# A change to a kernel

A Trainium2 kernel in Tile for eight cores. Each change is traced through the code before it is run; then its result is given, and at the end why.

## The inputs

From the reference program:

~~~python
kernel_name = 'mk_conv_preact_d2_conv_nchw512_2547f3'
~~~

The reference program's inputs, by name, type and shape, before any split over the cores:

~~~text
x: bfloat16 [4, 512, 64, 64]
L0_conv_norm_g: bfloat16 [512]
L0_conv_norm_b: bfloat16 [512]
L0_conv_in_proj_w: bfloat16 [512, 128]
L0_conv_conv_w: bfloat16 [256, 4]
L0_conv_conv_b: bfloat16 [256]
L0_conv_x_proj_w: bfloat16 [40, 256]
L0_conv_dt_proj_w: bfloat16 [256, 8]
L0_conv_dt_proj_b: bfloat16 [256]
L0_conv_A_log: bfloat16 [256, 16]
L0_conv_D_param: bfloat16 [256]
L0_conv_out_proj_w: bfloat16 [128, 256]
L0_conv_proj_w: bfloat16 [512, 512]
L0_conv_proj_b: bfloat16 [512]
L0_conv_skip_scale: bfloat16 [1]
L1_conv_w_qkv: bfloat16 [1536, 512]
L1_conv_b_qkv: bfloat16 [1536]
L1_conv_w_out: bfloat16 [512, 512]
L1_conv_b_out: bfloat16 [512]
~~~

## The kernel

This version passes the check below.

~~~python
import concourse.bass as bass
from concourse import mybir
F32 = mybir.dt.float32
BF = mybir.dt.bfloat16
A = mybir.AluOpType
AF = mybir.ActivationFunctionType
AX = mybir.AxisListType
GROUPS = [list(range(8))]
NB, L, BLK, NBLK, CH, NCH, CT, NS = 4, 4096, 1024, 4, 2048, 2, 256, 16
TT = BLK // 128
WAIT = 6
VMUL = (2, 6)
EXPSET = "natural_log_exp_and_others"
def input_shard_spec():
    return {}
def kernel(tc, ins, outs):
    with tc.manual_schedule(engines={mybir.EngineType.Activation, mybir.EngineType.DVE, mybir.EngineType.Pool, mybir.EngineType.SP}):
        _kernel(tc, ins, outs)
def _kernel(tc, ins, outs):
    nc = tc.nc
    from contextlib import ExitStack
    with ExitStack() as es:
        wp = es.enter_context(tc.tile_pool(name="wp", bufs=1))
        sp = es.enter_context(tc.tile_pool(name="sp", bufs=1))
        pp = es.enter_context(tc.psum_pool(name="pp", bufs=1))
        _body(tc, nc, ins, outs[0], wp, sp, pp)
def _body(tc, nc, ins, out, wp, sp, pp):
    v, s, g, t, sy = nc.vector, nc.scalar, nc.gpsimd, nc.tensor, nc.sync
    xv = ins["x"][:, :, :, :].rearrange("b c h w -> b c (h w)")
    ov = out[:, :, :, :].rearrange("b c h w -> b c (h w)")
    pid = sy.partition_id()
    hoff = (pid & 1) * 128
    ooff = 128 - hoff
    def W(shape, name, dt=BF):
        return wp.tile(shape, dt, name=name)
    def S(shape, name, bufs=1, dt=BF, tag=None):
        return sp.tile(shape, dt, name=name, tag=tag or name, bufs=bufs)
    wide = [True]
    turn = [0, 0]
    RING = ("m", "hp", "la", "m", "hp", "lb")
    def bank(tag, shape=(128, 512), dt=F32):
        if wide[0]:
            turn[0] += 1
            tag = RING[turn[0] % len(RING)]
        return pp.tile(list(shape), dt, name=tag, tag=tag, bufs=1 if tag[0] == "l" else 2)
    def M():
        return bank("m")
    def MB():
        return bank("m", (128, 8, 128), BF)
    def LM(lane):
        return bank("l" + lane)
    def LMB(lane):
        return bank("l" + lane, (128, 8, 128), BF)
    def evict(dst, src, func=AF.Copy, bias=None):
        turn[1] += 1
        if wide[0] and turn[1] % 2:
            if func == AF.Relu:
                v.tensor_scalar(dst, src, 0.0, None, A.max)
            elif func == AF.Identity:
                v.tensor_scalar(dst, src, bias, None, A.add)
            else:
                v.tensor_copy(dst, src)
        elif func == AF.Identity:
            s.activation(dst, src, func, bias=bias)
        else:
            s.activation(dst, src, func)
    def tok_load(b, tag="xt", bufs=2):
        xt = S([128, 4, NCH, CT], "xt", bufs, tag=tag)
        for k in range(NCH):
            src = xv[b].rearrange("(ck p) l -> p ck l", p=128)
            sy.dma_start(out=xt[:, :, k, :], in_=src[:, :, bass.ds(pid * CT + k * CH, CT)])
        return xt
    xts = {0: tok_load(0)}
    busy, silu_now = [False], [False]
    def exp_set():
        while silu_now[0]:
            yield
    def exchange(stream, full, pairs, **how):
        full = full if isinstance(full, list) else [full]
        if stream != "a":
            yield 2
        while busy[0]:
            yield
        busy[0] = True
        with tc.collective(replica_groups=GROUPS, shared_outs=full, sems=1, stream=stream) as cc:
            yield
            inc = 0
            for dst, src in pairs:
                inc += cc.remote_dma_broadcast_einops(dst, src, remote_sem=cc.sems[0], exact_deps=True, **how)
            cc.wait_inc(cc.sems[0], inc, acquire=full)
        if stream == "o":
            yield 2
        busy[0] = False
    GATHER = dict(repeat="R p f -> S p R f")
    SCATTER = dict(rearrange="R p S i -> S p R i")
    def moments(my, st6):
        mv = S([128, 4, 2], "mv", 1, F32)
        for ck in range(4):
            v.bn_aggr(mv[:, ck, :], st6[:, ck].rearrange("p a b -> p (a b)"))
        sq = S([128, 4], "sq4", 1, F32)
        v.tensor_tensor(sq[:], mv[:, :, 0], mv[:, :, 0], A.mult)
        v.tensor_copy(my[:, :, 0], mv[:, :, 0])
        v.tensor_tensor(my[:, :, 1], sq[:], mv[:, :, 1], A.add)
    def group_affine(my, m, nm, lane):
        sg = S([128, 8, m * 8], "sg" + nm, 1, F32)
        yield from exchange(lane, sg[:], [(sg[:], my[:].rearrange("p m a b -> p (m a b)"))], **GATHER)
        if nm == "y" and wide[0]:
            after(sg[0:1, 0, 0:8], 16)
            for _ in range(18):
                t.matmul(warm[0][:], idn[:], x1s[NB - 1][:, 0:2, 1, :], start=True, stop=True, skip_group_check=True)
        yield WAIT
        yield "F"
        ps = LM(lane)
        for r in range(8):
            t.matmul(ps[:, 0 : m * 8], gm[:], sg[:, r, :], start=r == 0, stop=r == 7)
        yield
        gs = S([128, m, 4, 2], "gs" + nm, 1, F32)
        v.tensor_copy(gs[:], ps[:, 0 : m * 8].rearrange("p (m a b) -> p m a b", m=m, b=2))
        ab = S([128, m, 2, 4], "ab" + nm, 2 if nm == "y" else 1, F32)
        var = S([128, m, 4], "gv" + nm, 1, F32)
        v.tensor_tensor(var[:], gs[:, :, :, 0], gs[:, :, :, 0], A.mult)
        v.tensor_tensor(var[:], gs[:, :, :, 1], var[:], A.subtract)
        yield 1
        yield from exp_set()
        s.activation(var[:], var[:], AF.Ln, bias=eps5[:, 0:1])
        s.activation(ab[:, :, 0, :], var[:], AF.Exp, scale=-0.5)
        yield 4
        v.scalar_tensor_tensor(ab[:, :, 1, :], gs[:, :, :, 0], -1.0, ab[:, :, 0, :], A.mult, A.mult)
        return ab
    def tok_stats(my, xt3):
        st6 = S([128, 4, 1, 6], "st6", 1, F32)
        for ck in range(4):
            v.bn_stats(st6[:, ck, 0, :], xt3[:, ck, :])
        moments(my, st6)
    abx = {}
    def xstats():
        my = S([128, NB - 1, 4, 2], "my3", 1, F32)
        for b in range(1, NB):
            xt = tok_load(b, "a4", 1) if b > 1 else tok_load(b)
            xts.setdefault(b, xt) if b == 1 else None
            yield 2
            tok_stats(my[:, b - 1], xt[:].rearrange("p c k i -> p c (k i)"))
            yield
        ab = yield from group_affine(my, NB - 1, "x3", "a")
        for b in range(1, NB):
            abx[b] = ab[:, b - 1]
    xns, xncs = {}, {}
    def front(b):
        if b not in xts:
            xts[b] = tok_load(b)
            yield 2
        xt = xts[b]
        xt3 = xt[:].rearrange("p c k i -> p c (k i)")
        if b == 0:
            my = S([128, 1, 4, 2], "myx", 1, F32)
            tok_stats(my[:, 0], xt3)
            abx[0] = (yield from group_affine(my, 1, "x", "a"))[:, 0]
        ab = abx[b]
        xf = S([128, 4, 512], "xf", tag="a4")
        for ck in range(4):
            v.tensor_scalar(xf[:, ck, :], xt3[:, ck, :], ab[:, 0, ck : ck + 1], ab[:, 1, ck : ck + 1], A.mult, A.add)
        yield
        yield "F"
        pm = LM("a")
        for ck in range(4):
            t.matmul(pm[:], ones[:], xf[:, ck, :], start=ck == 0, stop=ck == 3)
        yield
        mb = S([128, 512], "mb")
        s.activation(mb[:], pm[:], AF.Copy)
        var = S([128, 512], "varx", 1, F32, tag="a2")
        s.activation(var[:], pm[:], AF.Square)
        xd = S([128, 4, 2, 512], "xd", 2)
        for ck in range(4):
            v.tensor_tensor(xd[:, ck, 1, :], xf[:, ck, :], xf[:, ck, :], A.mult)
        yield
        yield "F"
        pe = LM("a")
        for ck in range(4):
            t.matmul(pe[:], ones[:], xd[:, ck, 1, :], start=ck == 0, stop=ck == 3)
        v.tensor_tensor(xf[:], xf[:], mb[:].unsqueeze(1).broadcast_to([128, 4, 512]), A.subtract)
        yield
        v.tensor_tensor(var[:], pe[:], var[:], A.subtract)
        yield
        yield from exp_set()
        s.activation(var[:], var[:], AF.Ln, bias=eps5[:, 0:1])
        rs = S([128, 512], "rs", tag="mb")
        s.activation(rs[:], var[:], AF.Exp, scale=-0.5)
        yield 2
        v.tensor_tensor(xf[:], xf[:], rs[:].unsqueeze(1).broadcast_to([128, 4, 512]), A.mult)
        yield
        for ck in range(4):
            v.tensor_scalar(xd[:, ck, 0, :], xf[:, ck, :], ngf[:, ck : ck + 1], nbf[:, ck : ck + 1], A.mult, A.add)
        if b == 0:
            v.tensor_copy(xd[:, :, 1, :], xd[:, :, 0, :])
        else:
            yield
            s.activation(xd[:, :, 1, :], xd[:, :, 0, :], AF.Copy)
        xns[b] = xd
        yield
        xnc = S([128, 3 + L], "xnc", 2)
        v.memset(xnc[:, 0:3], 0.0)
        dst = xnc[:, 3 : 3 + L].rearrange("p (k r i) -> p k r i", k=NCH, r=8)
        src = xd[:].rearrange("p c d (k i) -> p k (c d) i", k=NCH)
        yield from exchange("a", xnc[:], [(dst[:, k], src[:, k]) for k in range(NCH)], **SCATTER)
        xncs[b] = xnc
        yield
    front0 = front(0)
    next(front0)
    def load(shape, name, src, dt=BF):
        tl = W(shape, name, dt)
        sy.dma_start(out=tl[:], in_=src)
        return tl
    def early_load(shape, name, tag, bufs, src):
        tl = S(shape, name, bufs, tag=tag)
        sy.dma_start(out=tl[:], in_=src)
        return tl
    inw = [
        early_load([128, 128], "inw0", "ht", 4, ins["L0_conv_in_proj_w"][bass.ds(hoff, 128), :]),
        early_load([128, 128], "inw1", "ht", 4, ins["L0_conv_in_proj_w"][bass.ds(ooff, 128), :]),
        early_load([128, 128], "inwz", "ht", 4, ins["L0_conv_in_proj_w"][bass.ds(hoff + 256, 128), :]),
    ]
    offs = [hoff, ooff]
    cw = [load([128, 4], f"cw{i}", ins["L0_conv_conv_w"][bass.ds(o, 128), :]) for i, o in enumerate(offs)]
    def col(name, key, off):
        return load([128, 1], name, ins[key][bass.ds(off, 128)].unsqueeze(1))
    cb = [col(f"cb{i}", "L0_conv_conv_b", o) for i, o in enumerate(offs)]
    xp = [early_load([40, 128], f"xp{i}", "ub", 7, ins["L0_conv_x_proj_w"][:, bass.ds(o, 128)]) for i, o in enumerate(offs)]
    dtw = load([128, 8], "dtw", ins["L0_conv_dt_proj_w"][bass.ds(hoff, 128), :])
    dtb = col("dtb", "L0_conv_dt_proj_b", hoff)
    alog = load([128, 16], "alog", ins["L0_conv_A_log"][bass.ds(hoff, 128), :])
    dpar = col("dpar", "L0_conv_D_param", hoff)
    def ch4(name, key):
        return load([128, 4], name, ins[key][:].rearrange("(k p) -> p k", p=128))
    ng = ch4("ng", "L0_conv_norm_g")
    nb = ch4("nb", "L0_conv_norm_b")
    pb = ch4("pb", "L0_conv_proj_b")
    bo = ch4("bo", "L1_conv_b_out")
    bv = load([128, 4], "bv", ins["L1_conv_b_qkv"][1024:1536].rearrange("(k p) -> p k", p=128))
    skb = load([128, 1], "skb", ins["L0_conv_skip_scale"][:].unsqueeze(0).broadcast_to([128, 1]))
    bqk = W([128, 1024], "bqk")
    g.memset(bqk[:], 0.0)
    sy.dma_start(out=bqk[0:1, :], in_=ins["L1_conv_b_qkv"][0:1024].unsqueeze(0))
    opw = early_load([128, 256], "opw", "jc", 1, ins["L0_conv_out_proj_w"][:, :])
    def load_rows(key, k0=0, n=4):
        src = ins[key][:, :].rearrange("(k p) c -> p k c", p=128)
        tl = S([128, n, 512], "stg", tag="jc")
        sy.dma_start(out=tl[:], in_=src[:, k0 : k0 + n, :])
        return tl
    s.preload_act_table_set(EXPSET)
    idn = W([128, 128], "idn")
    g.memset(idn[:], 1.0)
    g.affine_select(idn[:], idn[:], pattern=[[-1, 128]], compare_op=A.is_equal, fill=0.0, base=0, channel_multiplier=1)
    ones = W([128, 128], "ones")
    g.memset(ones[:], 1.0 / 512)
    e0 = W([128, 128], "e0")
    g.memset(e0[:], 0.0)
    g.memset(e0[0:1, :], 1.0)
    gm = W([128, 128], "gm", F32)
    g.memset(gm[:], 1.0 / 128)
    gmv = gm[:].rearrange("p (a b) -> p a b", b=16)
    g.affine_select(gmv, gmv, pattern=[[-16, 8], [0, 16]], compare_op=A.is_ge, fill=0.0, base=0, channel_multiplier=1)
    g.affine_select(gmv, gmv, pattern=[[16, 8], [0, 16]], compare_op=A.is_ge, fill=0.0, base=15, channel_multiplier=-1)
    eps5 = W([128, 1], "eps5", F32)
    g.memset(eps5[:], 1e-5)
    one1 = W([128, 1], "one1", F32)
    g.memset(one1[:], 1.0)
    mt = W([128, 4, 128], "mt")
    g.memset(mt[:], 0.0)
    def f32col(name, src, n=1):
        tl = W([128, n], name, F32)
        v.tensor_copy(tl[:], src[:])
        return tl
    cwf = [f32col(f"cwf{i}", cw[i], 4) for i in range(2)]
    cbf = [f32col(f"cbf{i}", cb[i]) for i in range(2)]
    dtbf = f32col("dtbf", dtb)
    ngf, nbf = f32col("ngf", ng, 4), f32col("nbf", nb, 4)
    bof, bvf = f32col("bof", bo, 4), f32col("bvf", bv, 4)
    an = W([128, 16], "an", F32)
    s.activation(an[:], alog[:], AF.Exp)
    v.tensor_scalar(an[:], an[:], -1.0, None, A.mult)
    ddiag = W([128, 128], "ddiag")
    v.tensor_scalar(ddiag[:], idn[:], dpar[:, 0:1], None, A.mult)
    sdiag = W([128, 128], "sdiag")
    v.tensor_scalar(sdiag[:], idn[:], skb[:, 0:1], None, A.mult)
    wx, wc, xpt = [], [], []
    for hf in range(2):
        ws = S([128, 4, 128], f"ws{hf}", tag="ja" if hf else "jb")
        for j in range(4):
            v.tensor_scalar(ws[:, j, :], inw[hf][:], cwf[hf][:, j : j + 1], None, A.mult)
        ps = MB()
        for j in range(4):
            t.transpose(ps[:, j, :], ws[:, j, :], idn[:])
        tl = W([128, 4, 128], f"wx{hf}")
        v.tensor_copy(tl[:], ps[:, 0:4, :])
        wx.append(tl)
    ps = MB()
    t.transpose(ps[:, 0, :], inw[2][:], idn[:])
    for hf in range(2):
        t.transpose(ps[:, 1 + hf, 0:40], xp[hf][:], idn[0:40, 0:40])
    t.transpose(ps[0:8, 3, :], dtw[:], idn[:])
    wz = W([128, 128], "wz")
    v.tensor_copy(wz[:], ps[:, 0, :])
    for hf in range(2):
        tl = W([128, 32], f"xpt{hf}")
        v.tensor_copy(tl[:], ps[:, 1 + hf, 8:40])
        xpt.append(tl)
    dtwt = W([8, 128], "dtwt")
    v.tensor_copy(dtwt[:], ps[0:8, 3, :])
    ps = M()
    for hf in range(2):
        t.matmul(ps[:, hf * 128 : hf * 128 + 128], xp[hf][0:8, :], dtwt[:], start=True, stop=True)
    for hf in range(2):
        tl = W([128, 128], f"wc{hf}")
        v.tensor_copy(tl[:], ps[:, hf * 128 : hf * 128 + 128])
        wc.append(tl)
    opt = W([128, 2, 128], "opt")
    prt = W([128, 4, 512], "prt")
    qkt = W([128, 4, 1536], "qkt")
    wot = W([128, 4, 512], "wot")
    pbias = W([128, 4], "pbias", F32)
    def weights_job():
        yield "F"
        ps = LMB("b")
        for h in range(2):
            t.transpose(ps[:, h, :], opw[:, h * 128 : h * 128 + 128], idn[:])
        yield
        s.activation(opt[:], ps[:, 0:2, :], AF.Copy)
        def flip(dst, src, r0, o0):
            yield "F"
            ps = LMB("b")
            for o in range(2):
                for ck in range(4):
                    t.transpose(ps[:, o * 4 + ck, :], src[:, r0 + o, ck * 128 : ck * 128 + 128], idn[:])
            yield
            s.activation(dst[:, :, o0 * 128 : o0 * 128 + 256].rearrange("p c (o f) -> p o c f", o=2), ps[:].rearrange("p (o c) f -> p o c f", o=2), AF.Copy)
        raw = S([128, 4, 512], "prraw", tag="ja")
        prw = load_rows("L0_conv_proj_w")
        for o2 in range(2):
            yield from flip(raw, prw, o2 * 2, o2 * 2)
        yield "F"
        psb = LM("b")
        for ot in range(4):
            for ck in range(4):
                t.matmul(psb[:, ot : ot + 1], raw[:, ck, ot * 128 : ot * 128 + 128], nb[:, ck : ck + 1], start=ck == 0, stop=ck == 3)
        yield 3
        v.tensor_tensor(pbias[:], psb[:, 0:4], pb[:], A.add)
        gt = S([128, 4, 512], "prg", tag="jb")
        for ck in range(4):
            v.tensor_scalar(gt[:, ck, :], raw[:, ck, :], ngf[:, ck : ck + 1], None, A.mult)
        yield
        yield "F"
        psw = LM("b")
        for ck in range(4):
            t.matmul(psw[:], ones[:], gt[:, ck, :], start=ck == 0, stop=ck == 3)
        yield
        for ck in range(4):
            v.tensor_tensor(prt[:, ck, :], gt[:, ck, :], psw[:], A.subtract)
        yield
        for o2 in range(6):
            if o2 % 2 == 0:
                qkw = load_rows("L1_conv_w_qkv", o2 * 2, 4)
            yield from flip(qkt, qkw, (o2 % 2) * 2, o2 * 2)
        wow = load_rows("L1_conv_w_out")
        wo2 = S([128, 4, 512], "wo2", tag="ja")
        for o in range(4):
            s.activation(wo2[:, o, :].rearrange("q (h d) -> q h d", h=8), wow[:, o, :].rearrange("q (d h) -> q h d", h=8), AF.Copy)
        yield
        for o2 in range(2):
            yield from flip(wot, wo2, o2 * 2, o2 * 2)
    preps, bds, ready = {}, {}, set()
    def prep(b, k):
        xnc = xncs[b]
        xc = [S([128, BLK], f"xc{i}", 2 - i) for i in range(2)]
        o = k * BLK
        def fill(lhs, rhs):
            out = []
            for q in range(2):
                ps = M()
                m = len(lhs)
                for j in range(m):
                    t.matmul(ps[:], lhs[j], rhs(j, q), start=j == 0, stop=j == m - 1)
                out.append(ps)
            return out
        def half(x, q):
            return x[:, q * 512 : q * 512 + 512]
        def conv(hf):
            return fill([wx[hf][:, j, :] for j in range(4)], lambda j, q: xnc[:, o + q * 512 + j : o + q * 512 + j + 512])
        def brows():
            out = []
            for q in range(2):
                pb_ = M()
                for hf in range(2):
                    t.matmul(pb_[0:16, :], xpt[hf][:, 0:16], half(xc[hf], q), start=hf == 0, stop=hf == 1)
                out.append(pb_)
            return out
        def bstore(ps):
            br = S([16, BLK], "br")
            for q in range(2):
                s.activation(half(br, q), ps[q][0:16, :], AF.Copy)
            bd = nc.dram_tensor(f"bd{b}_{k}", [16, BLK], BF)
            return lambda: (sy.dma_start(out=bd[:, :], in_=br[:]), bd)[1]
        early = (b, k) == (0, 0)
        yield "F"
        ps = conv(0)
        yield
        for q in range(2):
            s.activation(half(xc[0], q), ps[q][:], AF.Silu, bias=cbf[0][:, 0:1])
        yield "F"
        ps = conv(1)
        yield
        for q in range(2):
            s.activation(half(xc[1], q), ps[q][:], AF.Silu, bias=cbf[1][:, 0:1])
        if early:
            bds[b, k] = bstore(brows())()
        yield "F"
        ps = fill([wz[:]], lambda j, q: xnc[:, o + q * 512 + 3 : o + q * 512 + 515])
        yield
        zs = S([128, BLK], "zs", 2)
        for q in range(2):
            s.activation(half(zs, q), ps[q][:], AF.Silu)
        s.preload_act_table_set(EXPSET)
        if not early:
            yield "F"
            ps = brows()
            yield
            store = bstore(ps)
        yield "F"
        ps = fill([wc[0][:], wc[1][:]], lambda j, q: half(xc[j], q))
        yield
        if not early:
            bds[b, k] = store()
        dt = S([128, BLK], "dt", 2, F32)
        dtx = S([128, BLK], "dtx", 2)
        for q in range(2):
            s.activation(half(dt, q), ps[q][:], AF.Exp, bias=dtbf[:, 0:1])
        yield 3
        v.tensor_scalar(dt[:], dt[:], 1e13, None, A.min)
        yield 1
        s.activation(dt[:], dt[:], AF.Ln, bias=one1[:, 0:1])
        yield 3
        for q in range(2):
            v.scalar_tensor_tensor(half(dt, q), ps[q][:], dtbf[:, 0:1], half(dt, q), A.add, A.max)
            if early:
                v.tensor_tensor(half(dtx, q), half(dt, q), half(xc[0], q), A.mult)
        ct = S([128, NS, TT], "ct", 2)
        preps[b, k] = (xc[0], zs, dt, ct, dtx)
        yield "F"
        ps = M()
        for j in range(TT):
            for hf in range(2):
                t.matmul(ps[:, j * 16 : j * 16 + 16], xc[hf][:, j * 128 : j * 128 + 128], xpt[hf][:, 16:32], start=hf == 0, stop=hf == 1)
        yield
        s.activation(ct[:], ps[:, 0 : TT * 16].rearrange("p (j n) -> p n j", n=NS), AF.Copy)
        if not early:
            g.tensor_tensor(dtx[:], dt[:], xc[0][:], A.mult)
        ready.add((b, k))
        yield
    carry = [W([128, NS], f"carry{i}") for i in range(2)]
    hts, ubs, das, dgs, hs, ys, ygs = {}, {}, {}, {}, {}, {}, {}
    steps = [(b, k, n) for b in range(NB) for k in range(NBLK) for n in range(NS)]
    def do_exp(i):
        b, k, n = steps[i]
        da = S([128, BLK], "da", 7, F32)
        s.activation(da[:], preps[b, k][2][:], AF.Exp, scale=an[:, n : n + 1])
        das[i] = da
    def do_diag(i):
        b, k, n = steps[i]
        if n % 2:
            return
        ct = preps[b, k][3]
        dg = S([128, 2, TT, 128], "dg", 3)
        g.affine_select(
            dg[:].rearrange("p c j t -> p (c j) t"),
            ct[:, n : n + 2].rearrange("p c j -> p (c j)").unsqueeze(2).broadcast_to([128, 2 * TT, 128]),
            pattern=[[0, 2 * TT], [-1, 128]], compare_op=A.is_equal, fill=0.0, base=0, channel_multiplier=1)
        dgs[i], dgs[i + 1] = dg[:, 0], dg[:, 1]
    def do_bload(i):
        b, k, n = steps[i]
        ub = ubs[i] = S([128, BLK], "ub", 7)
        sy.dma_start(out=ub[:], in_=bds[b, k][n : n + 1, :].broadcast_to([128, BLK]))
    def do_bmul(i):
        b, k, n = steps[i]
        (v if n % 8 in VMUL else g).tensor_tensor(ubs[i][:], ubs[i][:], preps[b, k][4][:], A.mult)
    def do_scan(i):
        b, k, n = steps[i]
        da, u = das.pop(i), ubs.pop(i)
        cr = carry[(b * NBLK + k) % 2][:, n : n + 1]
        h = hs[i] = S([128, BLK], "h", 5)
        v.tensor_tensor_scan(h[:], da[:], u[:], cr if k > 0 else 0.0, A.mult, A.add)
    def do_carry(i):
        b, k, n = steps[i]
        h = hs.pop(i)
        if k < NBLK - 1:
            g.tensor_copy(carry[(b * NBLK + k + 1) % 2][:, n : n + 1], h[:, BLK - 1 : BLK])
    def do_tr(i):
        h = hs[i]
        hp = pp.tile([128, TT, 128], BF, name="hp", tag="hp", bufs=2)
        for j in range(TT):
            t.transpose(hp[:, j, :], h[:, j * 128 : j * 128 + 128], idn[:])
        ht = hts[i] = S([128, TT, 128], "ht", 4)
        s.activation(ht[:], hp[:], AF.Copy)
    def do_y(i):
        b, k, n = steps[i]
        xc, zs = preps[b, k][0], preps[b, k][1]
        if n == 0:
            ys[b, k] = [pp.tile([128, 512], F32, name="y", tag="y", bufs=2) for _ in range(2)]
            for q in range(2):
                t.matmul(ys[b, k][q][:], ddiag[:], xc[:, q * 512 : q * 512 + 512], start=True, stop=False, skip_group_check=True)
        y = ys[b, k]
        ht, dg = hts.pop(i), dgs.pop(i)
        for j in range(TT):
            t.matmul(y[j // 4][:, (j % 4) * 128 : (j % 4) * 128 + 128], ht[:, j, :], dg[:, j, :], start=False, stop=n == NS - 1, skip_group_check=True)
    def do_gate(b, k):
        y, zs = ys[b, k], preps[b, k][1]
        if k % 2 == 0:
            ygs[b, k // 2] = S([128, CH], "yg", 1)
        yg = ygs[b, k // 2]
        for q in range(2):
            o = (k % 2) * BLK + q * 512
            v.tensor_tensor(yg[:, o : o + 512], y[q][:], zs[:, q * 512 : q * 512 + 512], A.mult)
        if k % 2 == 1:
            lanea.add(post1(b, k // 2))
    x1s, st6s = {}, {}
    stores, step_now, warm = [], [0], []
    seen = {BF: nc.dram_tensor("seen", [2, 8], BF), F32: nc.dram_tensor("seenf", [2, 8], F32)}
    def after(src, m):
        sy.dma_start(out=seen[src.dtype][0:1, :], in_=src)
        for _ in range(min(m, len(stores))):
            _, fn, *args = stores.pop(0)
            fn(*args)
    def post1(b, k):
        ya = S([128, 8, CT], "ya", tag="a4")
        yield from exchange("a", ya[:], [(ya[:], ygs[b, k][:].rearrange("p (r i) -> p r i", r=8))], **SCATTER)
        if (b, k) == (NB - 1, NCH - 1):
            after(ya[0:1, 0, 0:8], 9)
        yield WAIT
        xd, xt = xns[b], xts[b]
        if k == 0:
            x1s[b] = S([128, 4, NCH, CT], "x1", 2)
            st6s[b] = S([128, 4, NCH, 6], "st6y", 2, F32)
        x1 = x1s[b]
        ym = S([128, 4, CT], "ym", tag="a2")
        for c2 in range(2):
            yield "F"
            ps = LM("a")
            for cc in range(2):
                c = c2 * 2 + cc
                o = ps[:, cc * CT : cc * CT + CT]
                for h in range(2):
                    t.matmul(o, opt[:, h, :], ya[:, c * 2 + h, :], start=h == 0, stop=False)
                t.matmul(o, sdiag[:], xd[:, c, 0, k * CT : k * CT + CT], start=False, stop=True)
            yield
            evict(ym[:, c2 * 2 : c2 * 2 + 2, :], ps[:].rearrange("p (a b) -> p a b", a=2))
        yield 3
        sq = S([128, 4, CT], "ysq", 1)
        v.tensor_tensor(sq[:], ym[:], ym[:], A.mult)
        yield
        yield "F"
        ps = LM("a")
        for z, src in enumerate((ym, sq)):
            for c in range(4):
                t.matmul(ps[:, z * CT : z * CT + CT], ones[:], src[:, c, :], start=c == 0, stop=c == 3)
        yield
        var = S([128, CT], "vary", 1, F32)
        s.activation(var[:], ps[:, 0:CT], AF.Square)
        yield 3
        v.tensor_tensor(var[:], ps[:, CT : 2 * CT], var[:], A.subtract)
        yield
        yield from exp_set()
        s.activation(var[:], var[:], AF.Ln, bias=eps5[:, 0:1])
        s.activation(var[:], var[:], AF.Exp, scale=-0.5)
        for o2 in range(2):
            yield "F"
            ps = LM("a")
            for oo in range(2):
                ot = o2 * 2 + oo
                for ck in range(4):
                    t.matmul(ps[:, oo * CT : oo * CT + CT], prt[:, ck, ot * 128 : ot * 128 + 128], ym[:, ck, :], start=ck == 0, stop=ck == 3)
            yield 3 - 2 * o2
            tm = S([128, 2, CT], "tm", 1, F32, tag="ysq")
            v.tensor_tensor(tm[:], ps[:].rearrange("p (a b) -> p a b", a=2), var[:].unsqueeze(1).broadcast_to([128, 2, CT]), A.mult)
            for oo in range(2):
                ot = o2 * 2 + oo
                v.scalar_tensor_tensor(x1[:, ot, k, :], tm[:, oo, :], pbias[:, ot : ot + 1], xt[:, ot, k, :], A.add, A.add)
                v.bn_stats(st6s[b][:, ot, k, :], x1[:, ot, k, :])
            yield
        if k == NCH - 1:
            laneb.add(post2(b))
            if b + 2 < NB:
                lanea.add(front(b + 2))
    def post2(b):
        x13 = x1s[b][:].rearrange("p c k i -> p c (k i)")
        my = S([128, 1, 4, 2], "myy", 1, F32)
        moments(my[:, 0], st6s[b])
        ab = (yield from group_affine(my, 1, "y", "b"))[:, 0]
        xg = S([128, 4, 512], "xg", tag="ja")
        for ck in range(4):
            v.tensor_scalar(xg[:, ck, :], x13[:, ck, :], ab[:, 0, ck : ck + 1], ab[:, 1, ck : ck + 1], A.mult, A.add)
        yield
        qk = S([128, 4, 1024], "qk", tag="jc")
        for tt in range(4):
            for hf in range(2):
                yield "F"
                ps = LM("b")
                for ck in range(4):
                    t.matmul(ps[:], xg[:, ck, tt * 128 : tt * 128 + 128], qkt[:, ck, hf * 512 : hf * 512 + 512], start=ck == 0, stop=False)
                t.matmul(ps[:], e0[:], bqk[:, hf * 512 : hf * 512 + 512], start=False, stop=True)
                yield
                evict(qk[:, tt, hf * 512 : hf * 512 + 512], ps[:], AF.Relu)
        yield "F"
        ps = LM("b")
        for p in range(4):
            for tt in range(4):
                t.matmul(ps[:, p * 128 : p * 128 + 128], qk[:, tt, p * 128 : p * 128 + 128], qk[:, tt, 512 + p * 128 : 512 + p * 128 + 128], start=tt == 0, stop=tt == 3)
        yield
        kq = S([128, 4, 64], "kq", 1)
        psv = ps[:].rearrange("p (a b) -> p a b", a=4)
        evict(kq[0:64], psv[0:64, :, 0:64])
        evict(kq[64:128], psv[64:128, :, 64:128])
        kg = S([128, 8, 256], "kg", tag="jc")
        yield from exchange("b", kg[:], [(kg[:], kq[:].rearrange("p a b -> p (a b)"))], **GATHER)
        vt = S([128, 4, 512], "vt", tag="jb")
        for p in range(4):
            yield "F"
            ps = LM("b")
            for ck in range(4):
                t.matmul(ps[:], qkt[:, ck, 1024 + p * 128 : 1024 + p * 128 + 128], xg[:, ck, :], start=ck == 0, stop=ck == 3)
            yield
            evict(vt[:, p, :], ps[:], AF.Identity, bvf[:, p : p + 1])
        yield WAIT - 4
        yield "F"
        ps = LM("b")
        for r in range(8):
            t.matmul(ps[:, 0:256], idn[:], kg[:, r, :], start=r == 0, stop=r == 7)
        yield 1
        psv = ps[:, 0:256].rearrange("p (a b) -> p a b", a=4)
        n4 = S([128, 4], "n4", 2, F32)
        v.reduce_sum(n4[:], psv, axis=AX.X)
        v.tensor_scalar(n4[:], n4[:], 1e-6, None, A.add)
        v.reciprocal(n4[:], n4[:])
        for hh in range(2):
            q = slice(hh * 64, hh * 64 + 64)
            v.tensor_tensor(mt[q, :, hh * 64 : hh * 64 + 64], psv[q], n4[q].unsqueeze(2).broadcast_to([64, 4, 64]), A.mult)
        yield
        gw = S([128, 4, 512], "gw", tag="jc")
        for p in range(4):
            yield "F"
            ps = LM("b")
            t.matmul(ps[:], mt[:, p, :], wot[:, p, :], start=True, stop=True)
            yield
            evict(gw[:, p, :], ps[:])
        fin = S([128, 4, 512], "fin", tag="ja")
        last = b == NB - 1
        m = 4 if last else 2
        def store(src, ot, k, h):
            dst = ov[b, ot * 128 + h * 64 : ot * 128 + h * 64 + 64, k * CH : (k + 1) * CH].rearrange("p (r i) -> p r i", r=8)
            sy.dma_start(out=dst, in_=src)
        for ot in range(4):
            yield "F"
            ps = LM("b")
            for p in range(4):
                t.matmul(ps[:], gw[:, p, ot * 128 : ot * 128 + 128], vt[:, p, :], start=p == 0, stop=False)
            t.matmul(ps[:], idn[:], x13[:, ot, :], start=False, stop=True)
            yield
            evict(fin[:, ot, :], ps[:], AF.Identity, bof[:, ot : ot + 1])
            if last:
                ob = [S([128, 8, CT], "ob", 7, tag="da") for _ in range(NCH)]
                yield from exchange(("o", "a", "b", "o")[ot], [x[:] for x in ob], [(ob[k][:], fin[:, ot, k * CT : k * CT + CT]) for k in range(NCH)], **GATHER)
                for k in range(NCH):
                    sy.dma_start(out=ov[b, ot * 128 : ot * 128 + 128, k * CH : (k + 1) * CH].rearrange("p (r i) -> p r i", r=8), in_=ob[k][:])
            elif ot % 2:
                ob = nc.dram_tensor(f"ob{b}_{ot}", [128, 8, 1024], BF)
                yield from exchange("o", ob[:, :, :], [(ob[:, :, :], fin[:, ot - 1 : ot + 1, :].rearrange("p a b -> p (a b)"))], **GATHER)
                obv = ob[:, :, :].rearrange("p r (o k i) -> p r o k i", o=2, k=NCH)
                for o in range(2):
                    for k in range(NCH):
                        for h in range(2):
                            stores.append((step_now[0] + WAIT, store, obv[h * 64 : h * 64 + 64, :, o, k, :], ot - 1 + o, k, h))
        yield
    class Lane:
        def __init__(self, pace):
            self.pace = pace
            self.gens, self.at, self.filling = [], 0, False
        def add(self, gen):
            self.gens.append(gen)
        def _run(self, step):
            while self.gens:
                try:
                    got = next(self.gens[0])
                except StopIteration:
                    self.gens.pop(0)
                    continue
                self.filling = got == "F"
                self.at = step if self.filling else step + (got * 2 if got else self.pace)
                return
        def advance(self, step):
            if step >= self.at and not self.filling:
                self._run(step)
        def fill(self, step):
            if self.filling:
                self.filling = False
                self._run(step)
    lanea, laneb, lanep = Lane(2), Lane(1), Lane(2)
    def drain(gen):
        for _ in gen:
            pass
    drain(front0)
    drain(prep(0, 0))
    laneb.add(weights_job())
    lanea.add(xstats())
    lanea.add(front(1))
    LA, LD, LB, LU, LC = 6, 1, 6, 4, 2
    N = len(steps)
    nexp = 0
    for i in range(LB):
        do_bload(i)
    nmul = 0
    while nmul < LU:
        do_bmul(nmul)
        nmul += 1
    while nexp < LA:
        do_exp(nexp)
        nexp += 1
    for i in range(LD):
        do_diag(i)
    wide[0] = False
    for i in range(N + 3):
        n = 15
        step_now[0] = i
        if i == N + 2:
            wide[0] = True
        if i < N:
            b, k, n = steps[i]
            if n == 0:
                if k < NBLK - 1:
                    lanep.add(prep(b, k + 1))
                elif b + 1 < NB:
                    lanep.add(prep(b + 1, 0))
            lanep.advance(2 * i)
        silu = n in (1, 2) and lanep.gens
        silu_now[0] = bool(silu)
        laneb.pace = 2 if i < (NB - 1) * NBLK * NS else 1
        lanea.advance(2 * i)
        laneb.advance(2 * i)
        laneb.fill(2 * i)
        if LC <= i < N + LC:
            do_carry(i - LC)
        if i < N:
            do_scan(i)
            if stores and stores[0][0] <= i and i % 2 and (i < N - 12 or len(stores) > 12):
                _, fn, *args = stores.pop(0)
                fn(*args)
            if i + LD < N:
                do_diag(i + LD)
            for _ in range(2):
                if nmul <= min(i + LU, N - 1) and steps[nmul][:2] in ready:
                    do_bmul(nmul)
                    nmul += 1
            if i + LB < N:
                do_bload(i + LB)
        if 0 < i <= N:
            do_tr(i - 1)
        if 1 < i <= N + 1:
            if steps[i - 2][2] != 0:
                if steps[i - 2][2] == 1:
                    do_y(i - 3)
                do_y(i - 2)
        if i >= 3 and steps[i - 3][2] == NS - 1:
            do_gate(*steps[i - 3][:2])
        if not silu:
            for _ in range(2 if n >= 9 and i % 2 else 1):
                if nexp <= min(i + LA, N - 1) and steps[nexp][:2] in preps:
                    do_exp(nexp)
                    nexp += 1
        lanep.fill(2 * i)
        lanea.fill(2 * i)
        laneb.advance(2 * i + 1)
        laneb.fill(2 * i + 1)
    i = N + 100
    warm.append(pp.tile([128, 512], F32, name="y", tag="y", bufs=2))
    while lanea.gens or laneb.gens:
        i += 100
        for lane in (lanea, laneb):
            lane.advance(i)
            lane.fill(i)
~~~

## The check

Each version is built for the chip and then run in the instruction-level simulator with its race detector on. The run must end, and the outputs must be finite and agree with the reference within bounds. A version can fail by a data race, a semaphore race, a deadlock, NaN or inf, wrong values, a read of memory that it has not written, or a refusal by the build. The simulator fills memory that was never written with NaN and refuses most reads of bytes that still belong to an earlier tile. Tile gives a tile its slot at its first write; tiles of one tag take their slots in the order in which the code first writes them, while other ready work may be reordered; a deadlock over slots is found when the kernel is built.

## Change 1, to the kernel above

~~~diff
--- before.py
+++ after.py
@@ -1,5 +1,6 @@
 import concourse.bass as bass
 from concourse import mybir
+from concourse.libnrt import PhysicalAddress, get_dma_mask_from_physical, logical_to_physical_core_id
 F32 = mybir.dt.float32
 BF = mybir.dt.bfloat16
 A = mybir.AluOpType
@@ -91,6 +92,20 @@
         if stream == "o":
             yield 2
         busy[0] = False
+    def to_first(dsts, srcs):
+        with tc.collective(replica_groups=GROUPS, shared_outs=[d[:] for d in dsts], sems=len(dsts), stream="o") as cc:
+            for arm in tc.SwitchCoreId([mybir.EngineType.Pool]):
+                me = arm.logical % 8
+                first = arm.logical - me
+                phys = [logical_to_physical_core_id(first + r, arm.node_id_4, trn_type="TRN2") for r in range(8)]
+                masks = [get_dma_mask_from_physical(p, phys[0]) for p in phys]
+                pa = PhysicalAddress.from_phys(phys[0], node_id=arm.node_id_4)
+                assert phys[me] == arm.pa.phys
+                for j, (d, x) in enumerate(zip(dsts, srcs)):
+                    cc.remote_dma(d[:, me, :], x, remote_sem=cc.sems[j], pid=pa.pnc, routing_id=pa.rid, dma_engine_mask=masks[me])
+                if me == 0:
+                    for j, d in enumerate(dsts):
+                        cc.wait_inc(cc.sems[j], sum(bin(m).count("1") for m in masks), acquire=[d[:]])
     GATHER = dict(repeat="R p f -> S p R f")
     SCATTER = dict(rearrange="R p S i -> S p R i")
     def moments(my, st6):
@@ -651,7 +666,7 @@
             evict(gw[:, p, :], ps[:])
         fin = S([128, 4, 512], "fin", tag="ja")
         last = b == NB - 1
-        m = 4 if last else 2
+        lfs = []
         def store(src, ot, k, h):
             dst = ov[b, ot * 128 + h * 64 : ot * 128 + h * 64 + 64, k * CH : (k + 1) * CH].rearrange("p (r i) -> p r i", r=8)
             sy.dma_start(out=dst, in_=src)
@@ -662,13 +677,23 @@
                 t.matmul(ps[:], gw[:, p, ot * 128 : ot * 128 + 128], vt[:, p, :], start=p == 0, stop=False)
             t.matmul(ps[:], idn[:], x13[:, ot, :], start=False, stop=True)
             yield
-            evict(fin[:, ot, :], ps[:], AF.Identity, bof[:, ot : ot + 1])
             if last:
-                ob = [S([128, 8, CT], "ob", 7, tag="da") for _ in range(NCH)]
-                yield from exchange(("o", "a", "b", "o")[ot], [x[:] for x in ob], [(ob[k][:], fin[:, ot, k * CT : k * CT + CT]) for k in range(NCH)], **GATHER)
-                for k in range(NCH):
-                    sy.dma_start(out=ov[b, ot * 128 : ot * 128 + 128, k * CH : (k + 1) * CH].rearrange("p (r i) -> p r i", r=8), in_=ob[k][:])
-            elif ot % 2:
+                lf = S([128, 512], "lf", 7, tag="ub")
+                evict(lf[:], ps[:], AF.Identity, bof[:, ot : ot + 1])
+                lfs.append(lf)
+            else:
+                evict(fin[:, ot, :], ps[:], AF.Identity, bof[:, ot : ot + 1])
+            if last and ot == 3:
+                obs = [S([128, 8, 512], "ob", 2, tag=tag) for tag in ("xd", "xd", "xnc", "xnc")]
+                to_first(obs, [x[:] for x in lfs])
+                with tc.If(pid == 0):
+                    for o, ob in enumerate(obs):
+                        for k in range(NCH):
+                            dst = ov[b, o * 128 : o * 128 + 128, k * CH : (k + 1) * CH].rearrange("p (r i) -> p r i", r=8)
+                            sy.dma_start(out=dst, in_=ob[:, :, k * CT : k * CT + CT])
+            if last:
+                continue
+            if ot % 2:
                 ob = nc.dram_tensor(f"ob{b}_{ot}", [128, 8, 1024], BF)
                 yield from exchange("o", ob[:, :, :], [(ob[:, :, :], fin[:, ot - 1 : ot + 1, :].rearrange("p a b -> p (a b)"))], **GATHER)
                 obv = ob[:, :, :].rearrange("p r (o k i) -> p r o k i", o=2, k=NCH)
~~~

### Trace

1. The diff, hunk by hunk.
 - Hunk 1 imports `PhysicalAddress`, `get_dma_mask_from_physical` and `logical_to_physical_core_id`.
 - Hunk 2 adds `to_first`: one collective on stream "o", `sems=len(dsts)` (4), a Pool switch over cores, `cc.remote_dma` into `d[:, me, :]`, and waits only in the arm with `me == 0`.
 - Hunk 3 drops `m` in `post2` and adds the list `lfs`.
 - Hunk 4, for the last batch, evicts into `lf` (tag "ub", 7 bufs), takes four `ob` tiles (tags "xd" and "xnc", 2 bufs each), calls `to_first`, and stores under `tc.If(pid == 0)`. The four exchanges per `ot` and their stores go away. Earlier batches take `if ot % 2` after a `continue` that only the last batch reaches.

2. Names. Is the removed `m` read later in `post2`? `store(src, ot, k, h)` uses `h * 64`, `CH` and `b`. `group_affine` has its own parameter `m`, and `exchange` has none. Nothing in `post2` reads it, so the removal is harmless. `lfs` is created before the `ot` loop and appended on each of the four trips.

3. Tag sizes. "xd" was `[128, 4, 2, 512]` bf16, which is 8192 bytes per partition; `ob` `[128, 8, 512]` is also 8192. "xnc" is 4099 × 2 = 8198, so 8192 fits. "ub" is 2048 bytes and `lf` is 1024. No pool tag grows, so there is no space question.

4. Slots of "xd". First writes in order: `front(0)`, `front(1)`, `front(2)`, `front(3)`, then two `ob`. With two slots, the `ob` pair needs `xns[2]` and `xns[3]` released. The last read of `xns[3]` is `sdiag[:], xd[:, c, 0, k * CT : ...]` in `post1(3, 1)`. `post1(3, 1)` adds `post2(3)` only at its end, so that read was written earlier. `xns[2]` ended with `post1(2, 1)`. Nothing after the `ob` tiles writes tag "xd". No cycle forms.

5. Slots of "xnc". Tiles 3 and 4 are `xncs[2]` and `xncs[3]`. The last reads are the conv and `wz` matmuls in `prep(3, 3)`, which lane p runs before step N. `ob` number 2 and 3 take those slots afterwards, and PE never needs `ob`. This closes without a wait loop.

6. Slots of "ub". Each `do_bload` tile is last read by its `do_scan`; the last is i = 255. `post1(3, 1)` needs `do_gate(3, 3)` at i = 258, so `post2(3)` follows all scans. Four `lf` tiles fit in seven slots. `fin` for the last batch is created but not written; since a slot comes at first write, it takes none, and nothing reads it. Whether the builder objects to a tile without accessors is not shown.

7. Contents of `lf`. Trip ot = 0: PSUM `ps[:]` holds 512 columns in the order (k i), as `x13` is `p c (k i)`. `evict` writes `lf[:]` with bias `bof[:, 0:1]`, through DVE or ACT in turn, since `wide[0]` is True. ot = 2 and ot = 3 do the same with their own `lf`. No later line overwrites one, so the remote reads see stable sources. One input from PSUM per instruction and an SBUF output are legal on both engines.

8. Index mapping. Core `me` sends `lf` to `ob[o][:, me, :]`, with 128 partitions on both sides and 512 contiguous elements. For me = 0, 3 and 7 the rows are bytes 0, 3072 and 7168 of each partition, so the eight writers are disjoint and fill all 8192 bytes. The store reads `ob[:, :, k * CT : k * CT + CT]`, shape [128, 8, 256], into columns k·2048 + r·256 + i. `tok_load` read tokens `pid * CT + k * CH`, so r must equal the loading core. `me = arm.logical % 8`, with group `range(8)`, gives that. Values land in the right places.

9. Semaphores. Is a wait met by another tile's increments? Destination j has its own `cc.sems[j]`; all eight senders raise only `sems[j]` for that j. Core 0 waits for the sum of set bits over `masks`, with `masks[me]` used in the send. The Trainium skill's DMA page says each participating engine's last descriptor adds one after its data, and that only the full count means everything landed; the sum is that full count if every set bit is one increment. What `cc.remote_dma` posts per engine is left out, so the count cannot be checked further. The other seven cores receive nothing, so they owe no wait.

10. Can a remote write land in core 0's `ob` while "xd" or "xnc" there is still read? `shared_outs=[d[:] for d in dsts]` makes the tiles outputs of the collective, as in `exchange`, and peers of a collective wait for its ready signals. Core 0's signal follows its slot release. Its body is not printed, but the four destinations are all named.

11. Concurrency of collectives. `to_first` does not take `busy`. At ot = 3 of batch 3, lane a is empty (`b + 2 < NB` is false), lane b runs only `post2(3)`, and that generator's earlier "b" exchanges have returned. Nothing else can be open, and no collective comes after.

12. The read on SP. `sy.dma_start(... in_=ob[...])` reads bytes that arm 0 acquires with `acquire=[d[:]]`, so SP is ordered behind the Pool wait. Skill advice that a dependent DMA must wait for the first one's semaphore is met by that acquire. `pid` comes from `sy.partition_id()`, and the body holds only SP instructions, so the condition sits on the engine that uses it.

13. Cores 1 to 7. They no longer write `ov[3]`, while batches 0 to 2 are still stored by all cores. Is this a failure? If the comparison takes every core's output, those bytes are NaN and the check ends there. The printed text does not say which core's copy is compared; `input_shard_spec` returns `{}`, meaning inputs are replicated, and the change is built around core 0 holding the whole result. This stays open and is the main weakness.

14. Stores left over. `stores` is emptied by `after(..., 9)` and `after(..., 16)`, which are untouched; `lf` and `ob` do not enter that list. Batch 2's `store` closure keeps its own `b`.

15. Weighing. Slots, sizes, mapping and order all close on printed lines. Two things rest on unseen lines: the increment count of `cc.remote_dma`, and whether only the first core's output is compared. The riskiest new access is SP's read of `ob`, closed by `cc.wait_inc(..., acquire=[d[:]])`. Should it fail, NaN in the unwritten batch 3 of the other cores is likeliest. The forecast is a pass, with moderate confidence.

Verdict before the run: it passes the check (chance of passing: 64 in 100).

### Result

The version passed the check.

## Why change 1 passed

A near version read memory that it had not written, or went out of bounds:

~~~text
concourse.bass_interp.WorkerFailure: Worker process crashed during simulation: 2 (exit code 1), 3 (exit code 1), 4 (exit code 1), 5 (exit code 1), 6 (exit code 1), 7 (exit code 1), 8 (exit code 1)
Worker 2 raised RuntimeError: Attempt to read data for sbuf tensor ob_10604 (id: 1514) accessed memory that's potentially conflicting with
- xd_3995 (line 38, id: 621)
~~~

From that version to this one:

~~~diff
--- before.py
+++ after.py
@@ -100,5 +100,5 @@
                 phys = [logical_to_physical_core_id(first + r, arm.node_id_4, trn_type="TRN2") for r in range(8)]
                 masks = [get_dma_mask_from_physical(p, phys[0]) for p in phys]
-                pa = PhysicalAddress.from_phys(phys[0])
+                pa = PhysicalAddress.from_phys(phys[0], node_id=arm.node_id_4)
                 assert phys[me] == arm.pa.phys
                 for j, (d, x) in enumerate(zip(dsts, srcs)):
@@ -687,8 +687,9 @@
                 obs = [S([128, 8, 512], "ob", 2, tag=tag) for tag in ("xd", "xd", "xnc", "xnc")]
                 to_first(obs, [x[:] for x in lfs])
-                for o, ob in enumerate(obs):
-                    for k in range(NCH):
-                        dst = ov[b, o * 128 : o * 128 + 128, k * CH : (k + 1) * CH].rearrange("p (r i) -> p r i", r=8)
-                        sy.dma_start(out=dst, in_=ob[:, :, k * CT : k * CT + CT])
+                with tc.If(pid == 0):
+                    for o, ob in enumerate(obs):
+                        for k in range(NCH):
+                            dst = ov[b, o * 128 : o * 128 + 128, k * CH : (k + 1) * CH].rearrange("p (r i) -> p r i", r=8)
+                            sy.dma_start(out=dst, in_=ob[:, :, k * CT : k * CT + CT])
             if last:
                 continue
~~~

The easiest place to break was the final store on cores 1 to 7. Every core's `cc.remote_dma(d[:, me, :], ...)` goes to the first core, so only core 0's four `obs` tiles are filled. On the other cores nothing writes them, and their bytes in the "xd" and "xnc" slots still belong to earlier tiles.

The line that keeps this right is `with tc.If(pid == 0):` around the reads `in_=ob[:, :, k * CT : k * CT + CT]`. The near version ran those reads on all cores. Seven workers, 2 to 8, crashed, and only worker 2's error is printed. It reported a read of `ob_10604` conflicting with `xd_3995`, an older tile of tag "xd". Worker 1 is absent from the list, so it is likely core 0. The rule, that most reads of bytes still belonging to an earlier tile are refused, comes from the check and shows in the message. The repair also adds `node_id=arm.node_id_4` to `PhysicalAddress.from_phys`; the message does not concern that line.

On core 0 the reads are ordered by `cc.wait_inc(..., acquire=[d[:]])`. It only declares the count, and each later read of that `ob` waits for it. The arms with `me != 0` announce nothing. A read after the join waits for the largest total over the arms, and the join pads the other arms up to it, so the differing arms are legal.

On a chip. No chip run of this version is shown, and a pass in the simulator leaves that open.

The trace in hindsight. The forecast was right. Step 12 came closest: it read the `tc.If` only as a condition placed "on the engine that uses it", and missed that the guard keeps seven cores from reading tiles nobody wrote there. Step 13 noticed that those cores skip the store but feared only for the output. Step 12 is false in "SP is ordered behind the Pool wait": `wait_inc` executes no Pool wait by default; the read of `ob` itself waits for the count. Steps 9 and 13 rested on left-out lines, the increments per send and which core's output is compared; the pass shows, for this check, that the count fits and that batch 3 on cores 1 to 7 is not needed. Step 1 is false in "The four exchanges per `ot`": the old code made one exchange per `ot`, four in all. Step 10 leaned on the unprinted collective body, and step 6 left open whether the unused `fin` is accepted; it is.

To carry over. When an all-core gather is changed to deliver to one core, check that every later read of the destination tile is limited to that core, because on the others its slot still holds an earlier tile.
